# A change to a kernel

A Trainium2 kernel in Tile for eight cores. Each change is traced through the code before it is run; then its result is given, and at the end why.

## The inputs

From the reference program:

~~~python
kernel_name = 'mk_early_fusion_d1_tok_img1024_r4_d3165b'
~~~

The reference program's inputs, by name, type and shape, before any split over the cores:

~~~text
x: bfloat16 [8, 512, 256, 4]
txt: bfloat16 [8, 128, 256]
L0_tok_weight: bfloat16 [256, 4]
L0_tok_weighted_sum: bfloat16 [256, 256]
L0_attn_W_Q: bfloat16 [16, 64, 256]
L0_attn_b_Q: bfloat16 [16, 64]
L0_attn_W_K: bfloat16 [16, 64, 256]
L0_attn_b_K: bfloat16 [16, 64]
L0_attn_W_V: bfloat16 [16, 64, 256]
L0_attn_b_V: bfloat16 [16, 64]
L0_attn_W_O: bfloat16 [16, 256, 64]
L0_attn_b_O: bfloat16 [256]
L0_ffn_w_gate: bfloat16 [768, 256]
L0_ffn_w_up: bfloat16 [768, 256]
L0_ffn_w_down: bfloat16 [256, 768]
~~~

## The kernel

This version passes the check below. Lines that stand in the diff are not repeated here, as marked.

~~~python
import concourse.bass as bass
import concourse.tile as tile
from concourse import mybir
from concourse.masks import make_identity
FP = mybir.dt.float32
BF = mybir.dt.bfloat16
I16 = mybir.dt.int16
U16 = mybir.dt.uint16
I8 = mybir.dt.int8
ALU = mybir.AluOpType
AF = mybir.ActivationFunctionType
AX = mybir.AxisListType
GROUPS = [list(range(8))]
T = 640
NT = 5
NH = 16
def input_shard_spec():
    m = ("core_a", "core_b", "hbm")
    return {"x": (m, None, None, None), "txt": (m, None, None)}
def kernel(tc, ins, outs):
    nc = tc.nc
    out = outs[0]
    from contextlib import ExitStack
    with ExitStack() as es:
        const = es.enter_context(tc.sbuf_pool(name="const", bufs=1))
        big = es.enter_context(tc.sbuf_pool(name="big", bufs=1))
        work = es.enter_context(tc.sbuf_pool(name="work", bufs=2))
        small = es.enter_context(tc.sbuf_pool(name="small", bufs=2))
        ps = es.enter_context(tc.psum_pool(name="ps", bufs=1))
        def psb(dt, name, shape):
# ... lines 31 to 380 stand in the diff
~~~

## The check

Each version is built for the chip and then run in the instruction-level simulator with its race detector on. The run must end, and the outputs must be finite and agree with the reference within bounds. A version can fail by a data race, a semaphore race, a deadlock, NaN or inf, wrong values, a read of memory that it has not written, or a refusal by the build. The simulator fills memory that was never written with NaN and refuses most reads of bytes that still belong to an earlier tile. Tile gives a tile its slot at its first write; tiles of one tag take their slots in the order in which the code first writes them, while other ready work may be reordered; a deadlock over slots is found when the kernel is built. The race detector takes semaphore waits and drains, with what follows from them, as order. Queue order serves between TensorE's matmuls and transposes, except in the row-tile case below; on another engine it does not order a compute instruction's write after an earlier compute instruction's read, whatever the distance. It also counts as data races, when nothing orders them, two engines on one PSUM bank and 32-partition quadrant, reads included; two matmuls from different row tiles of one tiling mode into one bank and quadrant; and two Pool instructions in which different Q7 cores both read or both write the same 16 partitions, the cores being counted from each operand's start partition. A wait on an engine's compute instruction covers its earlier compute instructions. Most reads of SBUF or PSUM bytes last written under another tensor's name are refused, padding included.

## Change 1, to the kernel above

~~~diff
--- before.py
+++ after.py
@@ -31,350 +31,500 @@
             return ps.tile(shape, dt, name=name, tag="sc", bufs=3)
         def pss(dt, name, shape):
             return ps.tile(shape, dt, name=name, tag="acc", bufs=2)
+        es.enter_context(tc.manual_schedule(engines={mybir.EngineType.PE, mybir.EngineType.Activation, mybir.EngineType.DVE, mybir.EngineType.Pool}))
         ws = const.tile([128, 2, 256], BF, name="ws")
         wt4 = const.tile([128, 2, 4], BF, name="wt4")
         xs = big.tile([128, 4, 1024], BF, name="xs", tag="t_xs")
         tx = const.tile([128, 256], BF, name="tx")
-        wqkv = big.tile([128, 3, 8, 256], BF, name="wqkv", tag="t_ga")
-        wq, wk, wv = wqkv[:, 0], wqkv[:, 1], wqkv[:, 2]
-        wo = big.tile([128, 2, 1024], BF, name="wo")
+        wq = big.tile([128, 8, 256], BF, name="wq", tag="t_a")
+        wk = big.tile([128, 8, 256], BF, name="wk", tag="t_b")
+        wv = big.tile([128, 8, 256], BF, name="wv", tag="t_c")
+        wo = big.tile([128, 2, 1024], BF, name="wo", tag="t_d")
         wg = big.tile([128, 6, 256], BF, name="wg")
         wu = big.tile([128, 6, 256], BF, name="wu")
         wd = big.tile([128, 2, 768], BF, name="wd")
         bqk = const.tile([16, 128], BF, name="bqk")
         bv = const.tile([128, 1024], BF, name="bv")
         bo = const.tile([128, 256], BF, name="bo")
-        nc.scalar.dma_start(out=ws[:], in_=ins["L0_tok_weighted_sum"].rearrange("(c p) i -> p c i", p=128))
+        hkd = lambda a: a.rearrange("(j t) k d -> (t k) j d", t=2)
+        xv = ins["x"].rearrange("b (p n) i d -> p (b n) (i d)", n=4)
+        nc.sync.dma_start(out=ws[:], in_=ins["L0_tok_weighted_sum"].rearrange("(c p) i -> p c i", p=128))
         nc.scalar.dma_start(out=wt4[:], in_=ins["L0_tok_weight"].rearrange("(c p) d -> p c d", p=128))
-        xv = ins["x"].rearrange("b (p n) i d -> p (b n) (i d)", n=4)
-        for n in range(4):
+        nc.sync.dma_start(out=xs[:, 0, :], in_=xv[:, 0, :])
+        nc.scalar.dma_start(out=tx[:], in_=ins["txt"].rearrange("b p d -> p (b d)"))
+        for n in range(1, 4):
             nc.sync.dma_start(out=xs[:, n, :], in_=xv[:, n, :])
-        nc.scalar.dma_start(out=tx[:], in_=ins["txt"].rearrange("b p d -> p (b d)"))
-        hkd = lambda a: a.rearrange("(j t) k d -> (t k) j d", t=2)
-        nc.scalar.dma_start(out=wq, in_=hkd(ins["L0_attn_W_Q"]))
-        nc.scalar.dma_start(out=wk, in_=hkd(ins["L0_attn_W_K"]))
-        nc.sync.dma_start(out=wv, in_=hkd(ins["L0_attn_W_V"]))
-        nc.sync.dma_start(out=bqk[0:8, :], in_=ins["L0_attn_b_Q"].rearrange("(j t) k -> j (t k)", t=2))
-        nc.sync.dma_start(out=bqk[8:16, :], in_=ins["L0_attn_b_K"].rearrange("(j t) k -> j (t k)", t=2))
+        nc.sync.dma_start(out=wq[:], in_=hkd(ins["L0_attn_W_Q"]))
+        nc.sync.dma_start(out=wk[:], in_=hkd(ins["L0_attn_W_K"]))
+        nc.gpsimd.dma_start(out=bqk[0:8, :], in_=ins["L0_attn_b_Q"].rearrange("(j t) k -> j (t k)", t=2))
+        nc.gpsimd.dma_start(out=bqk[8:16, :], in_=ins["L0_attn_b_K"].rearrange("(j t) k -> j (t k)", t=2))
+        nc.sync.dma_start(out=wv[:], in_=hkd(ins["L0_attn_W_V"]))
         nc.sync.dma_start(
             out=bv[:], in_=ins["L0_attn_b_V"].rearrange("h k -> (h k)").partition_broadcast(128))
-        nc.sync.dma_start(out=bo[:], in_=ins["L0_attn_b_O"][:].partition_broadcast(128))
         nc.sync.dma_start(out=wg[:], in_=ins["L0_ffn_w_gate"].rearrange("(c p) h -> p c h", p=128))
         nc.sync.dma_start(out=wu[:], in_=ins["L0_ffn_w_up"].rearrange("(c p) h -> p c h", p=128))
-        nc.sync.dma_start(out=wd[:], in_=ins["L0_ffn_w_down"].rearrange("(c p) i -> p c i", p=128))
         wov = ins["L0_attn_W_O"].rearrange("h (c p) k -> p c h k", p=128)
         for c in range(2):
-            nc.scalar.dma_start(
+            nc.sync.dma_start(
                 out=wo[:, c, :].rearrange("p (h k) -> p h k", h=16), in_=wov[:, c])
+        nc.sync.dma_start(out=bo[:], in_=ins["L0_attn_b_O"][:].partition_broadcast(128))
+        nc.sync.dma_start(out=wd[:], in_=ins["L0_ffn_w_down"].rearrange("(c p) i -> p c i", p=128))
         ident = const.tile([128, 128], BF, name="ident")
         make_identity(nc, ident[:])
         identf = const.tile([128, 128], FP, name="identf")
         nc.gpsimd.tensor_copy(out=identf[:], in_=ident[:])
-        onesr = const.tile([1, 128], FP, name="onesr")
-        nc.gpsimd.memset(onesr[:], 1.0)
+        ones1 = const.tile([1, 128], FP, name="ones1")
+        nc.gpsimd.memset(ones1[:], 1.0)
+        mhalf = const.tile([128, 1], FP, name="mhalf")
+        nc.gpsimd.memset(mhalf[:], -0.5)
+        def copy(eng, out, in_):
+            if eng == "act":
+                nc.scalar.activation(out=out, in_=in_, func=AF.Copy)
+            else:
+                nc.vector.tensor_copy(out=out, in_=in_)
+        def tr8(dst, srcs, eng, big_slot=True):
+            n = len(srcs)
+            p = psb(BF, "tr", [128, n * 128]) if big_slot else pss(BF, "tr", [128, n * 128])
+            for i, b in enumerate(srcs):
+                nc.tensor.transpose(p[:, i * 128:(i + 1) * 128], b, ident[:])
+            copy(eng, dst, p[:])
         wc = big.tile([128, 2, 256, 4], BF, name="wc", tag="t_wc")
-        for c in range(2):
-            nc.vector.tensor_tensor(
-                out=wc[:, c], in0=ws[:, c, :].unsqueeze(2).to_broadcast([128, 256, 4]),
-                in1=wt4[:, c, :].unsqueeze(1).to_broadcast([128, 256, 4]), op=ALU.mult)
+        wt4f = const.tile([128, 2, 4], FP, name="wt4f")
+        nc.vector.tensor_copy(out=wt4f[:], in_=wt4[:])
+        for c, d in ((0, 0), (0, 1), (0, 2), (0, 3), (1, 0), (1, 1)):
+            nc.vector.tensor_scalar(out=wc[:, c, :, d], in0=ws[:, c, :], scalar1=wt4f[:, c, d:d + 1],
+                                    scalar2=None, op0=ALU.mult)
+        for c, d in ((1, 2), (1, 3)):
+            nc.scalar.activation(out=wc[:, c, :, d], in_=ws[:, c, :], func=AF.Copy, scale=wt4f[:, c, d:d + 1])
+        wcf = wc[:].rearrange("p c i d -> p c (i d)")
         wcT = big.tile([128, 8, 256], BF, name="wcT")
-        def transposes(dst, srcs, eng):
-            n = len(srcs)
-            p = psb(BF, "tr", [128, 2048])
-            for i, s in enumerate(srcs):
-                nc.tensor.transpose(p[:, i * 128:(i + 1) * 128], s, ident[:])
-            if eng == "act":
-                nc.scalar.activation(out=dst, in_=p[:, :n * 128], func=AF.Copy)
-            else:
-                nc.vector.tensor_copy(out=dst, in_=p[:, :n * 128])
-        wcf = wc[:].rearrange("p c i d -> p c (i d)")
-        transposes(wcT[:].rearrange("p k o -> p (k o)"),
-                   [wcf[:, c, k * 128:(k + 1) * 128] for k in range(8) for c in range(2)], "act")
         h = big.tile([128, NT, 256], FP, name="h")
         xnT = big.tile([128, 2, T], BF, name="xnT", tag="t_xnT")
-        eps = const.tile([128, 1], FP, name="eps")
-        nc.gpsimd.memset(eps[:], 1e-5)
-        def layernorm(src, dst):
+        lns = {}
+        def ln_a(key, src):
             st = small.tile([128, 6], FP, name="st")
             nc.vector.bn_stats(out=st[:], in_=src)
-            mv = small.tile([128, 2], FP, name="mv")
+            mv = small.tile([128, 2], FP, name="mv", bufs=3)
             nc.vector.bn_aggr(out=mv[:], in_=st[:])
-            ln = small.tile([128, 1], FP, name="ln")
-            nc.scalar.activation(out=ln[:], in_=mv[:, 1:2], func=AF.Ln, bias=eps[:])
-            rs = small.tile([128, 1], FP, name="rs")
-            nc.scalar.activation(out=rs[:], in_=ln[:], func=AF.Exp, scale=-0.5)
-            nc.vector.tensor_scalar(out=dst, in0=src, scalar1=mv[:, 0:1], scalar2=rs[:],
+            ve = small.tile([128, 1], FP, name="ve")
+            nc.vector.tensor_scalar(out=ve[:], in0=mv[:, 1:2], scalar1=1e-5, scalar2=None, op0=ALU.add)
+            rs = small.tile([128, 1], FP, name="rs", bufs=3)
+            nc.gpsimd.tensor_tensor(out=rs[:], in0=ve[:], in1=mhalf[:], op=ALU.pow)
+            lns[key] = (mv, rs, src)
+        def ln_b(key):
+            mv, rs, src = lns.pop(key)
+            xn = work.tile([128, 256], BF, name="xn", tag="xn", bufs=3)
+            nc.vector.tensor_scalar(out=xn[:], in0=src, scalar1=mv[:, 0:1], scalar2=rs[:],
                                     op0=ALU.subtract, op1=ALU.mult)
-        def ln_transpose(n, src, dstT):
-            xn = work.tile([128, 256], BF, name="xn")
-            layernorm(src, xn[:])
+            xns[key] = xn
+        def xn_transpose(n, xn, dstT, eng):
             p = pss(BF, "xntr", [128, 256])
             for c in range(2):
                 nc.tensor.transpose(p[:, c * 128:(c + 1) * 128], xn[:, c * 128:(c + 1) * 128], ident[:])
-            nc.vector.tensor_copy(out=dstT[:, :, n * 128:(n + 1) * 128],
-                                  in_=p[:].rearrange("p (c t) -> p c t", c=2))
-            return xn
-        nc.vector.tensor_copy(out=h[:, 4, :], in_=tx[:])
-        ln_transpose(4, h[:, 4, :], xnT)
+            copy(eng, dstT[:, :, n * 128:(n + 1) * 128], p[:].rearrange("p (c t) -> p c t", c=2))
         xT = big.tile([128, 4, 8, 128], BF, name="xT", tag="t_xT")
-        for n in range(4):
-            transposes(xT[:, n].rearrange("p k t -> p (k t)"),
-                       [xs[:, n, k * 128:(k + 1) * 128] for k in range(8)], "act" if n % 2 else "dve")
+        xns = {}
+        def x_tr(n, eng):
+            tr8(xT[:, n].rearrange("p k t -> p (k t)"), [xs[:, n, k * 128:(k + 1) * 128] for k in range(8)], eng)
+        def tok(n):
             p = pss(FP, "hp", [128, 256])
             for k in range(8):
                 nc.tensor.matmul(p[:], lhsT=xT[:, n, k, :], rhs=wcT[:, k, :], start=(k == 0), stop=(k == 7))
             nc.scalar.activation(out=h[:, n, :], in_=p[:], func=AF.Copy)
-            ln_transpose(n, h[:, n, :], xnT)
+            ln_a(n, h[:, n, :])
         wqT = big.tile([128, 8, 2, 128], BF, name="wqT")
         wkT = big.tile([128, 8, 2, 128], BF, name="wkT")
         wvT = big.tile([128, 2, 1024], BF, name="wvT")
         bqkT = const.tile([128, 16], FP, name="bqkT")
+        def w_tr(wT, w, hf, eng, big_slot=True):
+            tr8(wT[:, 4 * hf:4 * hf + 4].rearrange("p j c m -> p (j c m)"),
+                [w[:, j, c * 128:(c + 1) * 128] for j in range(4 * hf, 4 * hf + 4) for c in range(2)], eng, big_slot)
+        def wc_tr(hf, eng):
+            tr8(wcT[:, 4 * hf:4 * hf + 4].rearrange("p k o -> p (k o)"),
+                [wcf[:, c, k * 128:(k + 1) * 128] for k in range(4 * hf, 4 * hf + 4) for c in range(2)], eng)
+        nc.gpsimd.tensor_copy(out=h[:, 4, :], in_=tx[:])
+        x_tr(0, "act")
+        wc_tr(0, "dve")
+        ln_a(4, h[:, 4, :])
+        x_tr(1, "act")
+        wc_tr(1, "dve")
+        ln_b(4)
+        tok(0)
+        xn_transpose(4, xns[4], xnT, "act")
+        x_tr(2, "dve")
+        tok(1)
+        ln_b(0)
+        x_tr(3, "dve")
+        xn_transpose(0, xns[0], xnT, "act")
+        tok(2)
+        ln_b(1)
+        w_tr(wqT, wq, 0, "act")
+        xn_transpose(1, xns[1], xnT, "act")
+        tok(3)
+        ln_b(2)
+        w_tr(wkT, wk, 0, "dve")
+        xn_transpose(2, xns[2], xnT, "act")
+        ln_b(3)
         pb = pss(BF, "pb", [128, 16])
         nc.tensor.transpose(pb[:], bqk[:], ident[0:16, 0:16])
         nc.vector.tensor_copy(out=bqkT[:], in_=pb[:])
-        for (wT, w, e) in ((wqT, wq, "dve"), (wkT, wk, "act")):
-            transposes(wT[:].rearrange("p j c m -> p (j c m)"),
-                       [w[:, j, c * 128:(c + 1) * 128] for j in range(8) for c in range(2)], e)
-        transposes(wvT[:].rearrange("p c m -> p (c m)"),
-                   [wv[:, j, c * 128:(c + 1) * 128] for c in range(2) for j in range(8)], "dve")
+        w_tr(wqT, wq, 1, "dve")
+        xn_transpose(3, xns[3], xnT, "act")
         V = big.tile([128, NT, NH, 65], BF, name="V", tag="t_V")
         nc.gpsimd.memset(V[:, :, :, 64:65], 1.0)
-        def vproj(half):
-            for s in range(NT):
-                p = pss(FP, "vp", [128, 512])
-                for c in range(2):
-                    nc.tensor.matmul(p[:], lhsT=xnT[:, c, s * 128:(s + 1) * 128],
-                                     rhs=wvT[:, c, half * 512:(half + 1) * 512], start=(c == 0), stop=(c == 1))
-                nc.vector.tensor_tensor(
-                    out=V[:, s, half * 8:(half + 1) * 8, 0:64],
-                    in0=p[:].rearrange("p (h k) -> p h k", h=8),
-                    in1=bv[:, half * 512:(half + 1) * 512].rearrange("p (h k) -> p h k", h=8), op=ALU.add)
-        def qkproj(j):
+        hs = (slice(0, 64), slice(64, 128))
+        def v_tr(c):
+            tr8(wvT[:, c, :], [wv[:, j, c * 128:(c + 1) * 128] for j in range(8)], "dve", big_slot=False)
+        def vproj(half, s):
+            p = pss(FP, "vp", [128, 512])
+            for c in range(2):
+                nc.tensor.matmul(p[:], lhsT=xnT[:, c, s * 128:(s + 1) * 128],
+                                 rhs=wvT[:, c, half * 512:(half + 1) * 512], start=(c == 0), stop=(c == 1))
+            nc.vector.tensor_tensor(
+                out=V[:, s, half * 8:(half + 1) * 8, 0:64],
+                in0=p[:].rearrange("p (h k) -> p h k", h=8),
+                in1=bv[:, half * 512:(half + 1) * 512].rearrange("p (h k) -> p h k", h=8), op=ALU.add)
+        QT, KT, pTs = {}, {}, {}
+        def qk_chunks(j):
+            QT[j] = work.tile([128, T], BF, name="QT")
+            KT[j] = work.tile([128, T], BF, name="KT")
             res = []
-            for i, (wT, nm) in enumerate(((wqT, "QT"), (wkT, "KT"))):
-                t = work.tile([128, T], BF, name=nm)
+            for i, (wT, t) in enumerate(((wkT, KT[j]), (wqT, QT[j]))):
+                bcol = bqkT[:, (8 if i == 0 else 0) + j:(8 if i == 0 else 0) + j + 1]
                 for (a, b) in ((0, 512), (512, 640)):
-                    p = pss(FP, "qp", [128, b - a])
-                    for c in range(2):
-                        nc.tensor.matmul(p[:], lhsT=wT[:, j, c, :], rhs=xnT[:, c, a:b], start=(c == 0), stop=(c == 1))
-                    nc.vector.tensor_scalar(out=t[:, a:b], in0=p[:], scalar1=bqkT[:, i * 8 + j:i * 8 + j + 1],
-                                            scalar2=None, op0=ALU.add)
-                res.append(t)
+                    def f(wT=wT, t=t, a=a, b=b, bcol=bcol):
+                        p = pss(FP, "qp", [128, b - a])
+                        for c in range(2):
+                            nc.tensor.matmul(p[:], lhsT=wT[:, j, c, :], rhs=xnT[:, c, a:b], start=(c == 0), stop=(c == 1))
+                        nc.vector.tensor_scalar(out=t[:, a:b], in0=p[:], scalar1=bcol, scalar2=None, op0=ALU.add)
+                    res.append((0.53 if a == 0 else 0.15, f))
             return res
-        ctx = big.tile([128, NT, 1024], BF, name="ctx", tag="t_ctx")
-        rsum = const.tile([128, NH, NT], FP, name="rsum")
-        def scores(j, QT, KT):
-            pT = work.tile([128, NT, 2, T], BF, name="pT", tag="t_pT")
-            hs = (slice(0, 64), slice(64, 128))
-            for s in range(NT):
+        def s_units(j):
+            pT = pTs[j] = work.tile([128, NT, 2, T], BF, name="pT", tag="t_pT")
+            res = []
+            def main(s):
                 p = psb(FP, "s", [128, 2, 512])
                 for e in range(2):
-                    nc.tensor.matmul(p[:, e, :], lhsT=KT[hs[e], s * 128:(s + 1) * 128], rhs=QT[hs[e], 0:512],
+                    nc.tensor.matmul(p[:, e, :], lhsT=KT[j][hs[e], s * 128:(s + 1) * 128], rhs=QT[j][hs[e], 0:512],
                                      start=True, stop=True)
                 nc.scalar.activation(out=pT[:, s, :, 0:512], in_=p[:], func=AF.Exp, scale=0.125)
-            for (a, b) in ((0, 4), (4, 5)):
+            def rem(a, b):
                 p = psb(FP, "s", [128, 2, 512])
                 for s in range(a, b):
                     for e in range(2):
                         nc.tensor.matmul(p[:, e, (s - a) * 128:(s - a + 1) * 128],
-                                         lhsT=KT[hs[e], s * 128:(s + 1) * 128], rhs=QT[hs[e], 512:640],
+                                         lhsT=KT[j][hs[e], s * 128:(s + 1) * 128], rhs=QT[j][hs[e], 512:640],
                                          start=True, stop=True)
                 nc.scalar.activation(
                     out=pT[:, a:b, :, 512:640].rearrange("p s e q -> p e s q"),
                     in_=p[:, :, 0:(b - a) * 128].rearrange("p e (s q) -> p e s q", s=b - a),
                     func=AF.Exp, scale=0.125)
-            return pT
-        def pv(j, pT):
+            for s in range(NT):
+                res.append(lambda s=s: main(s))
+            res.append(lambda: rem(0, 4))
+            res.append(lambda: rem(4, 5))
+            return res
+        rsum = const.tile([128, NH, NT], FP, name="rsum")
+        ctxT = big.tile([128, 8, T], BF, name="ctxT", tag="t_ctxT")
+        ctxs = {}
+        def pv_chunks(j):
+            ctxs[j] = work.tile([128, NT, 128], BF, name="ctx")
+            res = []
             for e in range(2):
                 hh = 2 * j + e
-                p = pss(FP, "o", [128, NT, 65])
+                box = {}
                 for q in range(NT):
-                    for s in range(NT):
-                        nc.tensor.matmul(p[:, q, :], lhsT=pT[:, s, e, q * 128:(q + 1) * 128], rhs=V[:, s, hh, :],
-                                         start=(s == 0), stop=(s == NT - 1))
-                nc.vector.tensor_copy(out=rsum[:, hh, :].unsqueeze(2), in_=p[:, :, 64:65])
-                rc = small.tile([128, NT], FP, name="rc")
-                nc.vector.reciprocal(out=rc[:], in_=rsum[:, hh, :])
-                nc.vector.tensor_tensor(out=ctx[:, :, hh * 64:(hh + 1) * 64], in0=p[:, :, 0:64],
-                                        in1=rc[:].unsqueeze(2).to_broadcast([128, NT, 64]), op=ALU.mult)
+                    def f(q=q, e=e, hh=hh, box=box):
+                        if q == 0:
+                            box["p"] = pss(FP, "o", [128, NT, 65])
+                        p = box["p"]
+                        for s in range(NT):
+                            nc.tensor.matmul(p[:, q, :], lhsT=pTs[j][:, s, e, q * 128:(q + 1) * 128], rhs=V[:, s, hh, :],
+                                             start=(s == 0), stop=(s == NT - 1))
+                        if q == NT - 1:
+                            nc.vector.tensor_copy(out=rsum[:, hh, :].unsqueeze(2), in_=p[:, :, 64:65])
+                            rc = small.tile([128, NT], FP, name="rc")
+                            nc.vector.reciprocal(out=rc[:], in_=rsum[:, hh, :])
+                            nc.vector.tensor_tensor(out=ctxs[j][:, :, e * 64:(e + 1) * 64], in0=p[:, :, 0:64],
+                                                    in1=rc[:].unsqueeze(2).to_broadcast([128, NT, 64]), op=ALU.mult)
+                    res.append((0.17, f))
+            return res
+        def ctx_tr(j):
+            p = pss(BF, "ctr", [128, T])
+            for n in range(NT):
+                nc.tensor.transpose(p[:, n * 128:(n + 1) * 128], ctxs[j][:, n, :], ident[:])
+            nc.vector.tensor_copy(out=ctxT[:, j, :], in_=p[:])
         wgT = big.tile([128, 2, 768], BF, name="wgT")
         wuT = big.tile([128, 2, 768], BF, name="wuT")
         wdT = big.tile([128, 6, 256], BF, name="wdT")
         woT = big.tile([128, 8, 256], BF, name="woT", tag="t_wc")
-        def dequant(w):
-            f = w[:].rearrange("p c i -> p (c i)").rearrange("p (n b) -> p n b", b=32)
-            am = work.tile([128, 48], FP, name="am")
-            nc.vector.tensor_reduce(out=am[:], in_=f, axis=AX.X, op=ALU.max, apply_absolute_value=True)
-            nc.vector.tensor_scalar(out=am[:], in0=am[:], scalar1=1.0 / 7.0, scalar2=1e-12, op0=ALU.mult, op1=ALU.max)
-            rec = work.tile([128, 48], FP, name="rec")
-            nc.vector.reciprocal(out=rec[:], in_=am[:])
-            y = work.tile([128, 48, 32], FP, name="y", bufs=1)
-            nc.gpsimd.tensor_tensor(out=y[:], in0=f, in1=rec[:].unsqueeze(2).to_broadcast([128, 48, 32]), op=ALU.mult)
-            z = work.tile([128, 48, 32], I8, name="z", bufs=1)
-            nc.vector.tensor_scalar(out=z[:], in0=y[:], scalar1=-8.0, scalar2=7.0, op0=ALU.max, op1=ALU.min)
-            dq = work.tile([128, 1536], BF, name="dq", bufs=1)
-            nc.gpsimd.tensor_tensor(out=dq[:].rearrange("p (n b) -> p n b", b=32), in0=z[:],
-                                    in1=am[:].unsqueeze(2).to_broadcast([128, 48, 32]), op=ALU.mult)
-            return dq
-        def prep_gu(w, wT):
-            dq = dequant(w)
-            v = dq[:].rearrange("p (c i) -> p c i", c=6)
-            transposes(wT[:].rearrange("p c m -> p (c m)"),
-                       [v[:, j, c * 128:(c + 1) * 128] for c in range(2) for j in range(6)], "dve")
-        def prep_d():
-            dq = dequant(wd)
-            v = dq[:].rearrange("p (c i) -> p c i", c=2)
-            transposes(wdT[:].rearrange("p c m -> p (c m)"),
-                       [v[:, c, j * 128:(j + 1) * 128] for j in range(6) for c in range(2)], "dve")
-        def prep_o():
-            transposes(woT[:].rearrange("p c m -> p (c m)"),
-                       [wo[:, c, j * 128:(j + 1) * 128] for j in range(8) for c in range(2)], "dve")
-        QK = qkproj(0)
-        pTs = {}
-        pTs[0] = scores(0, *QK)
-        vproj(0)
+        dqs = {}
+        def dq_views(w):
+            return w[:].rearrange("p c i -> p (c i)").rearrange("p (n b) -> p n b", b=32)
+        def dq_max(w, nm, part):
+            f = dq_views(w)
+            if part == 0:
+                dqs[nm] = {"am": work.tile([128, 48], FP, name="am"), "rec": work.tile([128, 48], FP, name="rec")}
+            am, rec = dqs[nm]["am"], dqs[nm]["rec"]
+            b = slice(part * 16, part * 16 + 16)
+            nc.vector.tensor_reduce(out=am[:, b], in_=f[:, b], axis=AX.X, op=ALU.max, apply_absolute_value=True)
+            if part == 2:
+                nc.vector.tensor_scalar(out=am[:], in0=am[:], scalar1=1.0 / 7.0, scalar2=1e-12, op0=ALU.mult, op1=ALU.max)
+                nc.vector.reciprocal(out=rec[:], in_=am[:])
+                y = dqs[nm]["y"] = work.tile([128, 48, 32], FP, name="y", bufs=1)
+                nc.gpsimd.tensor_tensor(out=y[:], in0=f, in1=rec[:].unsqueeze(2).to_broadcast([128, 48, 32]), op=ALU.mult)
+        def dq_round(w, nm, part):
+            f = dq_views(w)
+            if part == 0:
+                dqs[nm]["z"] = work.tile([128, 48, 32], I8, name="z", bufs=1)
+            y, z, am = dqs[nm]["y"], dqs[nm]["z"], dqs[nm]["am"]
+            b = slice(part * 24, part * 24 + 24)
+            nc.vector.tensor_scalar(out=z[:, b], in0=y[:, b], scalar1=-8.0, scalar2=7.0, op0=ALU.max, op1=ALU.min)
+            if part == 1:
+                nc.gpsimd.tensor_tensor(out=f, in0=z[:], in1=am[:].unsqueeze(2).to_broadcast([128, 48, 32]), op=ALU.mult)
+        def gu_tr(w, wT, c):
+            tr8(wT[:, c, :], [w[:, j, c * 128:(c + 1) * 128] for j in range(6)], "dve", big_slot=False)
+        def d_tr(hf):
+            tr8(wdT[:, 3 * hf:3 * hf + 3].rearrange("p c m -> p (c m)"),
+                [wd[:, c, j * 128:(j + 1) * 128] for j in range(3 * hf, 3 * hf + 3) for c in range(2)], "dve", big_slot=False)
+        def o_tr(hf):
+            tr8(woT[:, 4 * hf:4 * hf + 4].rearrange("p c m -> p (c m)"),
+                [wo[:, c, j * 128:(j + 1) * 128] for j in range(4 * hf, 4 * hf + 4) for c in range(2)], "dve", big_slot=False)
+        for _, f in qk_chunks(0):
+            f()
+        hb = h
+        hhi = big.tile([128, NT, 256], BF, name="hhi")
+        hlo = big.tile([128, NT, 256], BF, name="hlo")
+        def residual():
+            nc.gpsimd.tensor_tensor(out=hb[:], in0=h[:], in1=bo[:].unsqueeze(1).to_broadcast([128, NT, 256]), op=ALU.add)
+            nc.gpsimd.tensor_copy(out=hhi[:], in_=hb[:])
+            nc.gpsimd.tensor_tensor(out=hlo[:], in0=hb[:], in1=hhi[:], op=ALU.subtract)
         for j in range(8):
+            fill = []
             if j + 1 < 8:
-                QK = qkproj(j + 1)
-                pTs[j + 1] = scores(j + 1, *QK)
+                fill += qk_chunks(j + 1)
+            if j == 0:
+                fill += [(0.53, lambda: v_tr(0)), (0.53, lambda: v_tr(1))]
+                fill += [(0.53, lambda s=s: vproj(0, s)) for s in range(NT)]
             if j == 1:
-                vproj(1)
-            pv(j, pTs.pop(j))
-            if j == 2:
-                prep_o()
-            if j == 3:
-                prep_gu(wg, wgT)
-            if j == 4:
-                prep_gu(wu, wuT)
-            if j == 5:
-                prep_d()
-        ctxT = big.tile([128, 8, T], BF, name="ctxT", tag="t_ctxT")
-        for n in range(NT):
-            p = psb(BF, "ctr", [128, 1024])
-            for c in range(8):
-                nc.tensor.transpose(p[:, c * 128:(c + 1) * 128], ctx[:, n, c * 128:(c + 1) * 128], ident[:])
-            dst = ctxT[:, :, n * 128:(n + 1) * 128]
-            src = p[:].rearrange("p (c t) -> p c t", c=8)
-            if n % 2:
-                nc.scalar.activation(out=dst, in_=src, func=AF.Copy)
-            else:
-                nc.vector.tensor_copy(out=dst, in_=src)
-        hb = h
-        nc.gpsimd.tensor_tensor(out=hb[:], in0=h[:], in1=bo[:].unsqueeze(1).to_broadcast([128, NT, 256]), op=ALU.add)
+                fill += [(0.53, lambda: w_tr(wkT, wk, 1, "dve", False))]
+            if j >= 1:
+                pvc = pv_chunks(j - 1)
+                if j >= 2:
+                    pvc.insert(5, (0.33, lambda j=j: ctx_tr(j - 2)))
+                fill += pvc
+            if j in (1, 2):
+                fill += [(0.53, lambda s=s: vproj(1, s)) for s in ((0, 1, 2) if j == 1 else (3, 4))]
+            if j in (3, 4):
+                fill += [(0.53, lambda j=j: o_tr(j - 3))]
+            if j in (5, 6):
+                fill += [(0.4, lambda j=j: gu_tr(wg, wgT, j - 5)), (0.4, lambda j=j: gu_tr(wu, wuT, j - 5))]
+            side = []
+            if 2 <= j <= 4:
+                w, nm = ((wg, "g"), (wu, "u"), (wd, "d"))[j - 2]
+                side += [lambda w=w, nm=nm, k=k: dq_max(w, nm, k) for k in range(3)]
+            if 3 <= j <= 5:
+                w, nm = ((wg, "g"), (wu, "u"), (wd, "d"))[j - 3]
+                side = [lambda w=w, nm=nm, k=k: dq_round(w, nm, k) for k in range(2)] + side
+            if j == 1:
+                side += [residual]
+            for i, f in enumerate(side):
+                fill.insert(2 + (i * len(fill)) // len(side), (0.0, f))
+            units = s_units(j)
+            batches = [units[0:2], units[2:4], units[4:6], units[6:7]]
+            tot = sum(t for t, _ in fill)
+            done = 0.0
+            fi = 0
+            for bi, b in enumerate(batches):
+                for u in b:
+                    u()
+                goal = tot * (bi + 1) / 4
+                while fi < len(fill) and (done < goal - 0.05 or bi == 3):
+                    done += fill[fi][0]
+                    fill[fi][1]()
+                    fi += 1
+        ctx_tr(6)
+        acc = []
+        for g in range(3):
+            p = psb(FP, "wop", [128, 2, 512])
+            acc += [p[:, 0, 0:256], p[:, 1, 0:256]]
+        sigd = small.tile([1, 1], FP, name="sigd")
+        nc.scalar.activation(out=sigd[:], in_=ones1[:, 0:1], func=AF.Sigmoid)
+        def wo_part(n):
+            nc.tensor.matmul(acc[n], lhsT=ident[:], rhs=hhi[:, n, :], start=True, stop=False)
+            nc.tensor.matmul(acc[n], lhsT=ident[:], rhs=hlo[:, n, :], start=False, stop=False)
+            for c in range(7):
+                nc.tensor.matmul(acc[n], lhsT=ctxT[:, c, n * 128:(n + 1) * 128], rhs=woT[:, c, :], start=False, stop=False)
+        wo_part(0)
+        wo_part(1)
+        for _, f in pv_chunks(7):
+            f()
+        for n in range(2, NT):
+            wo_part(n)
+        ctx_tr(7)
         h2 = big.tile([128, NT, 256], FP, name="h2")
         xn2T = big.tile([128, 2, T], BF, name="xn2T")
+        pmx = small.tile([128, NT], FP, name="pmx")
         for n in range(NT):
-            p = pss(FP, "wop", [128, 256])
-            for c in range(8):
-                nc.tensor.matmul(p[:], lhsT=ctxT[:, c, n * 128:(n + 1) * 128], rhs=woT[:, c, :],
-                                 start=(c == 0), stop=(c == 7))
-            nc.vector.tensor_tensor(out=h2[:, n, :], in0=p[:], in1=hb[:, n, :], op=ALU.add)
-            ln_transpose(n, h2[:, n, :], xn2T)
-        def global_scales(pm, n, name):
-            p1 = pss(FP, "gm1", [n, 128])
+            nc.tensor.matmul(acc[n], lhsT=ctxT[:, 7, n * 128:(n + 1) * 128], rhs=woT[:, 7, :], start=False, stop=True)
+        def ln2_tail(n):
+            xn_transpose(n, xns[n], xn2T, "act")
+            nc.vector.tensor_reduce(out=pmx[:, n:n + 1], in_=xns[n][:], axis=AX.X, op=ALU.max, apply_absolute_value=True)
+        for n in range(NT):
+            ln_a(n, acc[n])
+            nc.scalar.activation(out=h2[:, n, :], in_=acc[n], func=AF.Copy)
+            if n >= 1:
+                ln_b(n - 1)
+            if n >= 2:
+                ln2_tail(n - 2)
+        ln_b(NT - 1)
+        ln2_tail(NT - 2)
+        ln2_tail(NT - 1)
+        def global_scale(pm, name, fill=None):
+            p1 = pss(FP, "gm1", [1, 128])
             nc.tensor.transpose(p1[:], pm, identf[:])
-            mine = small.tile([n, 1], FP, name=name + "mine")
+            mine = small.tile([1, 1], FP, name=name + "mine")
             nc.vector.tensor_reduce(out=mine[:], in_=p1[:], axis=AX.X, op=ALU.max)
-            every = small.tile([n, 8], FP, name=name + "every")
+            every = small.tile([1, 8], FP, name=name + "every")
             with tc.collective(replica_groups=GROUPS, shared_outs=[every[:]], sems=1) as cc:
                 (recv,) = cc.sems
                 inc = cc.remote_dma_broadcast_einops(every[:].unsqueeze(2), mine[:], remote_sem=recv, repeat="R p f -> S p R f")
                 cc.wait_inc(recv, inc, acquire=[every[:]])
-            g = small.tile([n, 1], FP, name=name + "g")
-            nc.vector.tensor_reduce(out=g[:], in_=every[:], axis=AX.X, op=ALU.max)
-            sg = small.tile([n, 1], FP, name=name + "sg")
-            nc.vector.tensor_scalar(out=sg[:], in0=g[:], scalar1=1.0 / 32767.0, scalar2=1e-12, op0=ALU.mult, op1=ALU.max)
-            dg = small.tile([n, n], FP, name=name + "dg")
-            nc.vector.tensor_scalar(out=dg[:], in0=identf[0:n, 0:n], scalar1=sg[:], scalar2=None, op0=ALU.mult)
-            p2 = pss(FP, "gm2", [128, n])
-            ones_n = onesn[0:n, :]
-            nc.tensor.matmul(p2[:], lhsT=ones_n, rhs=dg[:], start=True, stop=True)
-            sc = small.tile([128, n], FP, name=name + "sc")
-            nc.vector.tensor_copy(out=sc[:], in_=p2[:])
-            inv = small.tile([128, n], FP, name=name + "inv")
+            if fill is not None:
+                fill()
+            p2 = pss(FP, "gm2", [128, 8])
+            nc.tensor.matmul(p2[:], lhsT=ones1[:], rhs=every[:], start=True, stop=True)
+            g = small.tile([128, 1], FP, name=name + "g")
+            nc.vector.tensor_reduce(out=g[:], in_=p2[:], axis=AX.X, op=ALU.max)
+            sc = small.tile([128, 1], FP, name=name + "sc")
+            nc.vector.tensor_scalar(out=sc[:], in0=g[:], scalar1=1.0 / 32767.0, scalar2=1e-12, op0=ALU.mult, op1=ALU.max)
+            inv = small.tile([128, 1], FP, name=name + "inv")
             nc.vector.reciprocal(out=inv[:], in_=sc[:])
             return sc, inv
-        onesn = const.tile([8, 128], FP, name="onesn")
-        nc.gpsimd.memset(onesn[:], 1.0)
-        pmx = small.tile([128, 1], FP, name="pmx")
-        xf = xn2T[:].rearrange("p c t -> p (c t)")
-        nc.vector.tensor_reduce(out=pmx[:], in_=xf, axis=AX.X, op=ALU.max, apply_absolute_value=True)
-        sx, ix = global_scales(pmx[:], 1, "x")
-        xi = big.tile([128, 2 * T], I16, name="xi", tag="t_xnT")
-        nc.vector.tensor_scalar(out=xi[:], in0=xf, scalar1=ix[:], scalar2=None, op0=ALU.mult)
+        pmx1 = small.tile([128, 1], FP, name="pmx1")
+        nc.vector.tensor_reduce(out=pmx1[:], in_=pmx[:], axis=AX.X, op=ALU.max)
+        sx, ix = global_scale(pmx1[:], "x", fill=lambda: (d_tr(0), d_tr(1)))
+        xi = big.tile([128, 2, T], I16, name="xi", tag="t_xnT")
         xq = big.tile([128, 2, T], BF, name="xq")
-        nc.vector.tensor_scalar(out=xq[:].rearrange("p c t -> p (c t)"), in0=xi[:], scalar1=sx[:], scalar2=None, op0=ALU.mult)
-        ga = big.tile([128, 6, T], FP, name="ga", tag="t_ga")
-        up = big.tile([128, 6, T], FP, name="up", tag="t_up")
-        pmg = small.tile([128, 2, 6], FP, name="pmg")
+        for hf in range(2):
+            sl = slice(hf * 320, (hf + 1) * 320)
+            nc.vector.tensor_scalar(out=xi[:, :, sl], in0=xn2T[:, :, sl], scalar1=ix[:], scalar2=None, op0=ALU.mult)
+            nc.vector.tensor_scalar(out=xq[:, :, sl], in0=xi[:, :, sl], scalar1=sx[:], scalar2=None, op0=ALU.mult)
+        ga = big.tile([128, 6, T], BF, name="ga", tag="t_xs")
+        up = big.tile([128, 6, T], BF, name="up", tag="t_xT")
+        class AbsMax:
+            def __init__(self, name):
+                self.name, self.n = name, 0
+                self.acc = small.tile([128, 6], FP, name=name + "acc")
+            def add(self, t):
+                nc.vector.tensor_reduce(out=self.acc[:, self.n:self.n + 1], in_=t, axis=AX.X, op=ALU.max,
+                                        apply_absolute_value=True)
+                self.n += 1
+            def result(self):
+                r = small.tile([128, 1], FP, name=self.name + "r")
+                nc.vector.tensor_reduce(out=r[:], in_=self.acc[:], axis=AX.X, op=ALU.max)
+                return r
+        def proj(m, wT, dst, am):
+            p = psb(FP, "gu", [128, 2, 512])
+            for hf in range(2):
+                for c in range(2):
+                    nc.tensor.matmul(p[:, hf, 0:320], lhsT=wT[:, c, m * 128:(m + 1) * 128],
+                                     rhs=xq[:, c, hf * 320:(hf + 1) * 320], start=(c == 0), stop=(c == 1))
+            nc.scalar.activation(out=dst[:, m, :].rearrange("p (a b) -> p a b", a=2), in_=p[:, :, 0:320], func=AF.Copy)
+            am.add(dst[:, m, :])
+        amg, ams = AbsMax("g"), AbsMax("s")
         for m in range(6):
-            for i, (wT, dst) in enumerate(((wgT, ga), (wuT, up))):
-                p = psb(FP, "gu", [128, 2, 512])
-                for hf in range(2):
-                    for c in range(2):
-                        nc.tensor.matmul(p[:, hf, 0:320], lhsT=wT[:, c, m * 128:(m + 1) * 128],
-                                         rhs=xq[:, c, hf * 320:(hf + 1) * 320], start=(c == 0), stop=(c == 1))
-                nc.scalar.activation(out=dst[:, m, :].rearrange("p (a b) -> p a b", a=2), in_=p[:, :, 0:320], func=AF.Copy)
-                nc.vector.tensor_reduce(out=pmg[:, i, m:m + 1], in_=p[:, :, 0:320], axis=AX.XY, op=ALU.max,
-                                        apply_absolute_value=True)
-        pm2 = small.tile([128, 2], FP, name="pm2")
-        nc.vector.tensor_reduce(out=pm2[:], in_=pmg[:], axis=AX.X, op=ALU.max)
-        s2, i2 = global_scales(pm2[:], 2, "gu")
-        gi = big.tile([128, 6, T], I16, name="gi")
-        ui = big.tile([128, 6, T], I16, name="ui", tag="t_ctx")
-        sig = work.tile([128, 6, T], FP, name="sig", tag="t_pT")
+            proj(m, wgT, ga, amg)
+        rg = amg.result()
+        amu = AbsMax("u")
+        class Skip:
+            def add(self, t):
+                pass
+        def ups():
+            for m in range(6):
+                proj(m, wuT, up, amu if m < 4 else Skip())
+        sg, ig = global_scale(rg[:], "g", fill=ups)
+        gi = work.tile([128, 6, T], I16, name="gi", tag="t_pT")
+        ui = big.tile([128, 6, T], I16, name="ui")
+        sig = work.tile([128, 6, T], BF, name="sig", tag="t_pT")
         sq = big.tile([128, 6, T], U16, name="sq", tag="t_ctxT")
-        gs = work.tile([128, 6, T], FP, name="gs", tag="t_pT")
-        pm3a = small.tile([128, 6], FP, name="pm3a")
+        gs = big.tile([128, 6, T], BF, name="gs", tag="t_V")
+        def st2_a(m):
+            nc.vector.tensor_scalar(out=gi[:, m], in0=ga[:, m], scalar1=ig[:], scalar2=None, op0=ALU.mult)
+            nc.scalar.activation(out=sig[:, m], in_=gi[:, m], func=AF.Sigmoid, scale=sg[:])
+        def st2_b(m):
+            nc.vector.tensor_scalar(out=sq[:, m], in0=sig[:, m], scalar1=65536.0, scalar2=65535.0, op0=ALU.mult, op1=ALU.min)
+            nc.vector.tensor_tensor(out=gs[:, m], in0=gi[:, m], in1=sq[:, m], op=ALU.mult)
+            ams.add(gs[:, m])
+        st2_a(0)
+        st2_a(1)
+        amu.add(up[:, 4])
+        amu.add(up[:, 5])
+        ru = amu.result()
         for m in range(6):
-            nc.vector.tensor_scalar(out=gi[:, m], in0=ga[:, m], scalar1=i2[:, 0:1], scalar2=None, op0=ALU.mult)
-            nc.scalar.activation(out=sig[:, m], in_=gi[:, m], func=AF.Sigmoid, scale=s2[:, 0:1])
-            nc.vector.tensor_scalar(out=sq[:, m], in0=sig[:, m], scalar1=65536.0, scalar2=65535.0, op0=ALU.mult, op1=ALU.min)
-            nc.vector.scalar_tensor_tensor(out=gs[:, m], in0=gi[:, m], scalar=1.0 / 65536.0, in1=sq[:, m],
-                                           op0=ALU.mult, op1=ALU.mult)
-            nc.vector.tensor_reduce(out=pm3a[:, m:m + 1], in_=gs[:, m], axis=AX.X, op=ALU.max, apply_absolute_value=True)
-            nc.vector.tensor_scalar(out=ui[:, m], in0=up[:, m], scalar1=i2[:, 1:2], scalar2=None, op0=ALU.mult)
+            if m + 2 < 6:
+                st2_a(m + 2)
+            st2_b(m)
+        k2 = small.tile([128, 1], FP, name="k2")
+        nc.vector.tensor_scalar(out=k2[:], in0=sg[:], scalar1=1.0 / 65536.0, scalar2=None, op0=ALU.mult)
+        rs_ = ams.result()
         pm3 = small.tile([128, 1], FP, name="pm3")
-        nc.vector.tensor_reduce(out=pm3[:], in_=pm3a[:], axis=AX.X, op=ALU.max)
-        nc.vector.tensor_scalar(out=pm3[:], in0=pm3[:], scalar1=s2[:, 0:1], scalar2=None, op0=ALU.mult)
-        s3, i3 = global_scales(pm3[:], 1, "si")
+        nc.vector.tensor_tensor(out=pm3[:], in0=rs_[:], in1=k2[:], op=ALU.mult)
+        box = {}
+        def uis():
+            su, iu = box["u"] = global_scale(ru[:], "u")
+            for m in range(6):
+                if m % 3 == 2:
+                    nc.scalar.activation(out=ui[:, m], in_=up[:, m], func=AF.Copy, scale=iu[:])
+                else:
+                    nc.vector.tensor_scalar(out=ui[:, m], in0=up[:, m], scalar1=iu[:], scalar2=None, op0=ALU.mult)
+        s3, i3 = global_scale(pm3[:], "si", fill=uis)
+        su, iu = box["u"]
         f3 = small.tile([128, 1], FP, name="f3")
-        nc.vector.tensor_tensor(out=f3[:], in0=i3[:], in1=s2[:, 0:1], op=ALU.mult)
+        nc.vector.tensor_tensor(out=f3[:], in0=i3[:], in1=k2[:], op=ALU.mult)
         gq = big.tile([128, 6, T], I16, name="gq", tag="t_xs")
-        op = big.tile([128, 6, T], FP, name="op", tag="t_ga")
-        pm4a = small.tile([128, 6], FP, name="pm4a")
+        op = big.tile([128, 6, T], BF, name="op", tag="t_xT")
+        amo = AbsMax("o")
         for m in range(6):
-            nc.vector.tensor_scalar(out=gq[:, m], in0=gs[:, m], scalar1=f3[:], scalar2=None, op0=ALU.mult)
-            nc.vector.scalar_tensor_tensor(out=op[:, m], in0=gq[:, m], scalar=1.0 / 32768.0, in1=ui[:, m],
-                                           op0=ALU.mult, op1=ALU.mult)
-            nc.vector.tensor_reduce(out=pm4a[:, m:m + 1], in_=op[:, m], axis=AX.X, op=ALU.max, apply_absolute_value=True)
+            if m in (0, 3):
+                nc.vector.tensor_scalar(out=gq[:, m], in0=gs[:, m], scalar1=f3[:], scalar2=None, op0=ALU.mult)
+            else:
+                nc.scalar.activation(out=gq[:, m], in_=gs[:, m], func=AF.Copy, scale=f3[:])
+        for m in (0, 1, 3, 2, 4, 5):
+            nc.vector.tensor_tensor(out=op[:, m], in0=gq[:, m], in1=ui[:, m], op=ALU.mult)
+            amo.add(op[:, m])
         f4 = small.tile([128, 1], FP, name="f4")
-        nc.vector.tensor_tensor(out=f4[:], in0=s3[:], in1=s2[:, 1:2], op=ALU.mult)
-        nc.vector.tensor_scalar(out=f4[:], in0=f4[:], scalar1=32768.0, scalar2=None, op0=ALU.mult)
+        nc.vector.tensor_tensor(out=f4[:], in0=s3[:], in1=su[:], op=ALU.mult)
+        ro = amo.result()
         pm4 = small.tile([128, 1], FP, name="pm4")
-        nc.vector.tensor_reduce(out=pm4[:], in_=pm4a[:], axis=AX.X, op=ALU.max)
-        nc.vector.tensor_scalar(out=pm4[:], in0=pm4[:], scalar1=f4[:], scalar2=None, op0=ALU.mult)
-        s4, i4 = global_scales(pm4[:], 1, "so")
+        nc.vector.tensor_tensor(out=pm4[:], in0=ro[:], in1=f4[:], op=ALU.mult)
+        s4, i4 = global_scale(pm4[:], "so")
         f5 = small.tile([128, 1], FP, name="f5")
         nc.vector.tensor_tensor(out=f5[:], in0=i4[:], in1=f4[:], op=ALU.mult)
-        oi = big.tile([128, 6, T], I16, name="oi", tag="t_xT")
+        oi = big.tile([128, 6, T], I16, name="oi", tag="t_ctxT")
         oq = big.tile([128, 6, T], BF, name="oq", tag="t_V")
-        for m in range(6):
-            nc.vector.tensor_scalar(out=oi[:, m], in0=op[:, m], scalar1=f5[:], scalar2=None, op0=ALU.mult)
-            nc.vector.tensor_scalar(out=oq[:, m], in0=oi[:, m], scalar1=s4[:], scalar2=None, op0=ALU.mult)
         y = big.tile([128, NT, 256], BF, name="yout")
+        every = work.tile([128, NT, 8, 256], BF, name="everyy", tag="t_evy", bufs=1)
+        def quant(n):
+            sl = slice(n * 128, (n + 1) * 128)
+            nc.vector.tensor_scalar(out=oi[:, :, sl], in0=op[:, :, sl], scalar1=f5[:], scalar2=None, op0=ALU.mult)
+            nc.vector.tensor_scalar(out=oq[:, :, sl], in0=oi[:, :, sl], scalar1=s4[:], scalar2=None, op0=ALU.mult)
+        quant(0)
+        quant(1)
         for n in range(NT):
+            if n + 2 < NT:
+                quant(n + 2)
             p = pss(FP, "dp", [128, 256])
             for m in range(6):
                 nc.tensor.matmul(p[:], lhsT=oq[:, m, n * 128:(n + 1) * 128], rhs=wdT[:, m, :],
                                  start=(m == 0), stop=(m == 5))
             nc.vector.tensor_tensor(out=y[:, n, :], in0=p[:], in1=h2[:, n, :], op=ALU.add)
-        every = big.tile([128, 8, NT * 256], BF, name="everyy", tag="t_up")
-        with tc.collective(replica_groups=GROUPS, shared_outs=[every[:]], sems=1) as cc:
-            (recv,) = cc.sems
-            inc = cc.remote_dma_broadcast_einops(
-                every[:], y[:].rearrange("p n d -> p (n d)"), remote_sem=recv, repeat="R p f -> S p R f")
-            cc.wait_inc(recv, inc, acquire=[every[:]])
-        nc.sync.dma_start(
-            out=out[:, 0:512, :].rearrange("b (p n) d -> p b (n d)", n=4), in_=every[:, :, 0:1024])
-        nc.scalar.dma_start(out=out[:, 512:640, :].rearrange("b p d -> p b d"), in_=every[:, :, 1024:1280])
+        with tc.collective(replica_groups=GROUPS, shared_outs=[every[:, n] for n in range(NT)], sems=NT) as cc:
+            incs = []
+            for n in range(NT):
+                incs.append(cc.remote_dma_broadcast_einops(every[:, n], y[:, n, :], remote_sem=cc.sems[n], repeat="R p f -> S p R f"))
+            for n in range(NT):
+                cc.wait_inc(cc.sems[n], incs[n], acquire=[every[:, n]])
+        xo = out[:, 0:512, :].rearrange("b (p n) d -> p n b d", n=4)
+        for n in range(NT):
+            nc.sync.dma_start(out=xo[:, n] if n < 4 else out[:, 512:640, :].rearrange("b p d -> p b d"), in_=every[:, n])
~~~

### Trace

1. Hunks in order.
 - `tc.manual_schedule(engines={PE, Activation, DVE, Pool})` is new.
 - Loads: wqkv splits into tags t_a, t_b, t_c, with wo on t_d. Most loads move to sync, bqk to gpsimd.
 - `ones1` and `mhalf` are new. `copy` and `tr8` replace `transposes`. wc is built per (c, d) with scalars from `wt4f`.
 - Layernorm splits into `ln_a`/`ln_b`, with `ALU.pow` on Pool.
 - V, Q/K, scores and PV become chunk lists interleaved by a budget. ctx becomes a two-slot work tile of [128, 5, 128].
 - Dequantisation is cut in parts and writes back into wg, wu, wd.
 - `hhi`/`hlo` are new BF tiles; Wo accumulates in three "sc" tiles, with the residual added on the PE.
 - Four scales are global, each with one collective. ga, up, sig, gs, op become BF with new tags. Output goes in five broadcasts.

2. Does PSUM hold? "sc" is [128, 2, 512] FP, 4 KiB, 2 banks, three slots: 6 banks. "acc" has two slots of at most 2 KiB: 2 banks. That makes 8 of 8. `tr8` with eight bf16 blocks is 2048 B, one bank, in either tag; `ctr` is 640 × 2 = 1280 B; `o` is 5 × 65 × 4 = 1300 B. The banks fit.

3. Does SBUF hold?
 - big: 8192 (t_xs) + 16384 (t_a..t_d) + 9216 (wg, wu, wd) + 8192 (t_wc, wcT) + 5120 (h) + 2560 (xnT) + 8192 (xT) + 12288 (wqT, wkT, wvT) + 10400 (V) + 10240 (ctxT) + 9216 (wgT, wuT, wdT) + 5120 (hhi, hlo) + 5120 (h2) + 5120 (xn2T, xq) + 7680 (ui) + 2560 (yout) = 125600 B.
 - work: 1536 + 5120 + 25600 + 2560 + 768 + 6144 + 1536 + 20480 = 63744 B.
 - const is about 6100 B and small a few KiB at most. The total is near 198 to 199 thousand against about 208 KiB, a margin of about 14 KiB.

4. With program order fixed, can a slot wait for a later release in the prologue? `ln_a(4)`, `ln_b(4)`, `tok(0)` → `ln_a(0)`, `tok(1)` → `ln_a(1)`, `ln_b(0)`: at most two `mv`/`rs` pairs are pending, with `bufs=3`. xn has three slots and each is transposed soon after `ln_b`. `tok(n)` needs `x_tr(n)` and both `wc_tr` halves, and all are written earlier. No cycle appears.

5. The attention loop, first trip j=0: fill holds `qk_chunks(1)`, `v_tr(0)`, `v_tr(1)`, then five `vproj(0, s)`. `s_units(0)` reads QT[0], KT[0], written before the loop. At `bi == 3` the while runs until fill is empty. Middle trip j=3: pT[3] takes pT[1]'s slot, whose reads were `pv_chunks(1)` in trip 2. `qk_chunks(4)` needs half 1 of wqT, written in the prologue, and of wkT, written in trip 1. Last trip j=7: `pv_chunks(6)` with `ctx_tr(5)` inserted at 5. Afterwards `ctx_tr(6)`, then `pv_chunks(7)`, whose ctx slot was ctx[5]'s, already transposed.

6. Can another "acc" tile take a bank from an open `o` tile? Between q=0 and q=4 only the zero-cost side functions and the score units intervene; the former use no PSUM and the latter use "sc". `ctx_tr` sits between e=0 and e=1. V half 1 (heads 8 up) is complete after trip 2 and first read in trip 5. This closes.

7. Dequantisation, single slots of y and z: trip 2 does `dq_max` g, trip 3 rounds g before the `dq_max` of u, since `side = round + side`. The insert positions rise with i, so y of u is written after y of g was read. `out=f` overwrites wg only after y has read it, both on Pool and tracked by Tile. `gu_tr` comes in trips 5 and 6, after the last round of u in trip 4. wd is finished in trip 5 and read by `d_tr` much later.

8. Residual in trip 1: `nc.gpsimd.tensor_copy(out=hhi[:], in_=hb[:])`, then `hlo = hb - hhi`. The tiles are `hhi = big.tile([128, NT, 256], BF, name="hhi")` and likewise `hlo`. A high/low split carries information only if the high part is narrower; here the copy is FP to BF, so hlo holds what the copy drops. What operands does the PE get?

9. `nc.tensor.matmul(acc[n], lhsT=ident[:], rhs=hhi[:, n, :], start=True, stop=False)`: `ident` is `const.tile([128, 128], BF)`, and the moving operand is BF. Both sides are therefore bf16 in this matmul. The fp32 PE work in this file matches its types: `nc.tensor.transpose(p1[:], pm, identf[:])` uses the FP identity, and `matmul(p2[:], lhsT=ones1[:], rhs=every[:])` has two FP operands. Every other matmul pairs BF with BF. The Trainium skill says that Fast Weight Load is off for fp32 weights and gives PE timing for bf16, but does not state whether bf16 and fp32 may be mixed in one matmul. The language of the kernel does separate the cases: an fp32 matmul loads its own weights, while bf16 weights go through a separate load. A bf16 weight under an fp32 moving stream falls between these two paths, which is the kind of operand pair a builder check rejects. The first residual matmul is in `wo_part(0)`, reached on every build.

10. The same pair, BF with BF, recurs with `hlo` on the next line, and for all n in 0..4. Nothing else stands between the tiles and the PE: no cast, no view.

11. Were the pair accepted, would the group hold? acc[0] and acc[1] are in different banks of one tile: `p[:, 0, 0:256]` and `p[:, 1, 0:256]`. Each bank has one group, opened by `start=True` and closed by c=7 with `stop=True`, so no `first_mm` clears another group. The Trainium skill states that clearing covers only the 2 KiB bank of the output. Values: identity times hb is exact enough.

12. The tail. `ln_a(n, acc[n])` and `h2` read the bank after stop; the three "sc" slots are released before `proj`. `fill` inside `global_scale` uses "acc" while `p1` is already read by `mine`. The nested "u" scale lies after the closing of the "si" collective block, so collectives do not nest. ga takes t_xs after xs, up takes t_xT; gi and sig take the two t_pT slots; gs takes t_V after pv(7); sq takes t_ctxT after the last Wo matmul; op takes t_xT after `uis` has read up; oq takes t_V after gq has read gs.

13. Columns of `AbsMax`: g, s and o are filled six times. u gets four in `ups` plus `amu.add(up[:, 4])` and `[:, 5]` before `result()`. No unwritten column remains. `ALU.pow` on Pool has both operands in SBUF as [128, 1] FP. The Trainium skill says nothing of pow there, a lesser doubt.

14. Weighing: slots, order, space and values close. What remains is a doubt whether the build takes the `wo_part` matmuls of `ident` with `hhi` and `hlo`, met on every schedule when the kernel is traced, before any simulation. The forecast is a refusal by the build at the first `wo_part` matmul; if that matmul is accepted, the version likely passes.

Verdict before the run: the build refuses it (chance of passing: 17 in 100).

### Result

The version passed the check.

## Why change 1 passed

A near version was refused by the build:

~~~text
AssertionError: tensor_tensor on nc.gpsimd: abs_max with in0 dt.bfloat16, in1 dt.bfloat16 and out dt.bfloat16 has no Pool-engine datapath: with a floating-point out the Pool engine runs only pow, or add, subtract and mult on floating-point inputs (neuron-cc: NCC_IBIR766 "the Pool engine only supports pow/add/subtract/mult for float TensorTensor", or NCC_IXCG966 / NCC_IXCG083 when in0 is a 32- or 64-bit integer); use nc.vector.tensor_tensor
~~~

From that version to this one:

~~~diff
--- before.py
+++ after.py
@@ -437,18 +437,15 @@
             proj(m, wgT, ga, amg)
         rg = amg.result()
-        uacc = big.tile([128, T], BF, name="uacc")
-        class PoolAbsMax:
-            n = 0
+        amu = AbsMax("u")
+        class Skip:
             def add(self, t):
-                nc.gpsimd.tensor_tensor(out=uacc[:], in0=t if self.n == 0 else uacc[:], in1=t, op=ALU.abs_max)
-                self.n += 1
-        amu = PoolAbsMax()
+                pass
         def ups():
             for m in range(6):
-                proj(m, wuT, up, amu)
+                proj(m, wuT, up, amu if m < 4 else Skip())
         sg, ig = global_scale(rg[:], "g", fill=ups)
-        gi = big.tile([128, 6, T], I16, name="gi")
+        gi = work.tile([128, 6, T], I16, name="gi", tag="t_pT")
         ui = big.tile([128, 6, T], I16, name="ui")
-        sig = big.tile([128, 6, T], BF, name="sig")
+        sig = work.tile([128, 6, T], BF, name="sig", tag="t_pT")
         sq = big.tile([128, 6, T], U16, name="sq", tag="t_ctxT")
         gs = big.tile([128, 6, T], BF, name="gs", tag="t_V")
@@ -462,4 +459,7 @@
         st2_a(0)
         st2_a(1)
+        amu.add(up[:, 4])
+        amu.add(up[:, 5])
+        ru = amu.result()
         for m in range(6):
             if m + 2 < 6:
@@ -471,8 +471,6 @@
         pm3 = small.tile([128, 1], FP, name="pm3")
         nc.vector.tensor_tensor(out=pm3[:], in0=rs_[:], in1=k2[:], op=ALU.mult)
-        ru = small.tile([128, 1], FP, name="ru")
         box = {}
         def uis():
-            nc.vector.tensor_reduce(out=ru[:], in_=uacc[:], axis=AX.X, op=ALU.max, apply_absolute_value=True)
             su, iu = box["u"] = global_scale(ru[:], "u")
             for m in range(6):
~~~

The near version was refused at `nc.gpsimd.tensor_tensor(out=uacc[:], in0=t if self.n == 0 else uacc[:], in1=t, op=ALU.abs_max)`. The deciding rule comes from the message: for a `tensor_tensor` with a floating-point output, Pool runs only pow, add, subtract and mult.

Here that class is gone. `amu = AbsMax("u")` takes its maximum with `nc.vector.tensor_reduce`. The Pool `ALU.pow` on two FP columns is the form that the message allows.

The replacement could have left columns unwritten. `amu if m < 4 else Skip()` fills four of six; `amu.add(up[:, 4])` and `amu.add(up[:, 5])` fill the rest before `ru = amu.result()`, and `ru` is complete before `global_scale(ru[:], "u")`. `gi` and `sig` now use the two `t_pT` slots, freed after `pv_chunks(6)` and `pv_chunks(7)`; 7680 B fits each 12800 B slot.

The matmul of BF `ident` with BF `hhi` was accepted by the build, and its values agreed in the simulator. A chip run of it is not run.

The trace in hindsight. Step 9 went wrong. From "falls between these two paths" it made a refusal, though `hhi` and `hlo` are BF, so no fp32 moving stream meets `ident`. `ident` is BF, so the restriction on fp32 weights did not touch it. The printed code states the dtype of each tile; reading it should have settled the doubt instead of letting it carry step 14.

Step 13 left pow on Pool as a lesser doubt; the message now names it as allowed. Its count of the u columns, four plus two, was right and closes what the near version's repair put at risk. Steps 2 to 7 recount correctly, including 125600 B and 63744 B. Step 1 miscounts the scales: `global_scale` is called five times, for x, g, u, si and so, each with one collective; and `sig` keeps its tag `t_pT`, so not all of the BF tiles have new tags. Step 12 is too broad on `fill`: `ups` takes its PSUM from "sc" through `proj`, not from "acc". Step 8 is right that `hlo` holds what the copy to BF drops, so the second residual matmul adds the low part of the residual. The second doubt, pow, is present in the passing version and harmless to the check.

To carry over. Before a reduction goes on Pool, check the op against what Pool runs for a floating-point output, and when it moves off Pool, count that every accumulator column is written before the final reduce. Do not forecast a refusal from a mixed-dtype matmul before reading the dtype of each tile in the code.
